# A change to a kernel

A Trainium2 kernel in raw Bass. Each change is traced through the code before it is run; then its result is given, and at the end why.

## The inputs

From the reference program:

~~~python
kernel_name = 'mk_perceiver_d1_seqx_r8_1e314c'
~~~

The reference program's inputs, by name, type and shape:

~~~text
x: float32 [1, 128, 512]
ctx_4096: float32 [1, 2048, 512]
L0_xattn_Wq: float32 [512, 512]
L0_xattn_Wk: float32 [512, 128]
L0_xattn_Wv: float32 [512, 128]
L0_xattn_Wo: float32 [512, 512]
L0_attn_in_proj_w: float32 [18560, 512]
L0_attn_conv_w: float32 [10240, 1, 4]
L0_attn_conv_b: float32 [10240]
L0_attn_dt_bias: float32 [128]
L0_attn_D: float32 [128]
L0_attn_norm_w: float32 [8192]
L0_attn_out_proj_w: float32 [512, 8192]
L0_ffn_W_gate: float32 [512, 8]
L0_ffn_b_gate: float32 [8]
L0_ffn_W_e: float32 [8, 512, 512]
L0_ffn_b_e: float32 [8, 512]
~~~

## The kernel

This version passes the check below. Parts that the changes do not touch are left out, as marked.

~~~python
from contextlib import ExitStack
import concourse.bass as bass
from concourse import mybir
F32 = mybir.dt.float32
BF16 = mybir.dt.bfloat16
F32R = mybir.dt.float32r
ALU = mybir.AluOpType
ACT = mybir.ActivationFunctionType
AX = mybir.AxisListType
P = 128
DM = 512
KC = DM // P
SK = 2048
HD = 16
KVH = 8
REP = 4
NKB = SK // P
KCOLS, QCOLS = SK, REP * P
SLOTS = 3
PAIRS = [(0, 0), (0, 1), (0, 2), (1, 0), (1, 1), (2, 0)]
KROWS = HD * len(PAIRS)
MROWS = 2
WARM = 9
KQ_LOADS = 12 * 16
KQ_EARLY = 12 * 16
KQ_REST = 6 * 16
SCALE = float(HD) ** -0.5
QN = 2
SBANKS = (4, 5, 7)
def score_bank(s, b):
    return SBANKS[(b + 2 * s) % 3]
NG = 8
GH = 16
GB = 8
HB = GB // 2
TAPS = 4
PADW = P + TAPS - 1
GROUP = GB * P
NPAR = 8
DT_MIN, DT_MAX = 0.001, 100.0
CPARTS = 3
NE = 8
EPS = 1e-5
C_ID, C_TRI, C_A, C_COMB, C_LT, C_SEL, C_END = 0, 128, 256, 384, 416, 480, 488
ORDER = (3, 4, 5, 6, 7, 0, 1, 2)
BLO = 32
BROWS = BLO + NE
E_BANK = (0, 1, 2, 3, 4, 5, 0, 1)
def build(nc, d):
    ctx = ExitStack()
    with ctx:
        def sb(name, shape, dt=F32):
            return ctx.enter_context(nc.sbuf_tensor(name, shape, dt))
        def sem(name):
            return ctx.enter_context(nc.semaphore(name))
        res = sb("res", [P, DM])
        xn = sb("xn", [P, DM])
        xT = sb("xT", [P, KC, P])
        cst = sb("cst", [P, C_END])
        identb = sb("identb", [P, P], BF16)
        warm = xT[:, 0:2].rearrange("p k n -> p (k n)").bitcast(BF16)
# ... lines 62 to 73 left out
        small = sb("small", [P, 160])
        be_raw = sb("be_raw", [P, DM])
        be_hl = sb("be_hl", [P, DM], F32R)
        sel = sb("sel", [P, NE, P], F32R)
        ps = ctx.enter_context(nc.psum_tensor("ps", [P, 8, 512], F32))
        ident = cst[:, C_ID:C_ID + P]
        tri = cst[:, C_TRI:C_TRI + P]
        acoef = cst[:, C_A:C_A + P]
        comb = cst[:, C_COMB:C_COMB + 32]
        lower = cst[:, C_LT:C_LT + NE * NE].rearrange("p (e j) -> p e j", e=NE)
        stats = small[:, 0:6]
        mean = small[:, 6:7]
        mv2 = small[:, 6:8]
        vareps = small[:, 8:9]
        rstd = small[:, 9:10]
        neghalf = small[:, 10:11]
        ones1 = small[:, 11:12]
        gvar = small[:, 12:13]
        grstd = small[:, 13:14]
# ... lines 93 to 99 left out
        B = sb("arena_b", [P, 12288])
        with ExitStack() as early:
            wo = early.enter_context(nc.sbuf_tensor("wo", [P, GB * DM], F32))
            bc = early.enter_context(nc.sbuf_tensor("bc", [P, 2048], F32))
            wg = early.enter_context(nc.sbuf_tensor("wg", [P, GB, KC, P], F32))
            wx = early.enter_context(nc.sbuf_tensor("wx", [P, GB, KC, P], F32))
            A = early.enter_context(nc.sbuf_tensor("arena_a", [P, 20480], F32))
        wo_l = sb("wo_low", [P, GB, DM], F32R)
        yw_h = sb("yw_high", [P, GB, P], F32R)
        yw_l = sb("yw_low", [P, GB, P], F32R)
        weg_h = sb("we_high_g", [P, 2, KC, DM], F32R)
        wex_h = sb("we_high_x", [P, 2, KC, DM], F32R)
        wo_h = sb("wo_high", [P, GB, DM], F32R)
        with ExitStack() as early:
            we = early.enter_context(nc.sbuf_tensor("we", [P, NE, KC, DM], F32))
        we_l = sb("we_low", [P, NE, KC, DM], F32R)
        x_h, x_l = yw_h[:, 0:KC], yw_l[:, 0:KC]
        weo_h = wo_h[:, :, :].rearrange("p (s k) n -> p s k n", s=2)
# ... lines 118 to 121 left out
        def carve(arena, sizes):
            at, out = 0, []
            for n in sizes:
                out.append(arena[:, at:at + n])
                at += n
            assert at <= arena.shape[1], (at, arena.shape)
            return out
        woa_s, pvs_s, pb_s, _, ctx_s = carve(A, [KC * DM, KVH * 512, 8 * 512, 2048, 4 * KC * 512])
        ctxT = ctx_s.rearrange("p (t k n) -> p t k n", t=4, k=KC)
        woa = woa_s.rearrange("p (k n) -> p k n", k=KC)
# ... lines 132 to 134 left out
        (wq_s, wk_s, wv_s, sp_s, kq_s, vw_s) = carve(
            B, [KC * DM, KC * P, KC * P, 3 * (KCOLS + QCOLS) // 2, SLOTS * (KCOLS + QCOLS) // 2,
                SLOTS * NKB * 32])
        wq = wq_s.rearrange("p (k n) -> p k n", k=KC)
# ... lines 139 to 142 left out
        vall = bc[:, :].rearrange("p (b h c) -> p b h c", b=NKB, h=KVH)
        vw = vw_s.rearrange("p (s b c) -> p s b c", s=SLOTS, b=NKB)
        csb = wq_s[:, 0:2 * 512].rearrange("p (f n) -> p f n", f=2)
        otok = wq_s[:, 1024:1024 + DM]
        (pre_s, xs_s, xdt_s, em_s, sg_s, xd_s, yg_s, yw_s, cb_s) = carve(
            B, [GB * PADW, 1024, 1024, 2048, 1024, 1024, 1024, 1024, 1024])
# ... lines 149 to 161 left out
        csparts = em_s[:, 8 * P:8 * P + CPARTS * P // 2].bitcast(BF16).rearrange("p (c n) -> p c n", c=CPARTS)
        re_ = B[:, GB * PADW:GB * PADW + 4 * DM].rearrange("p (b n) -> p b n", b=4)
        cmp1 = yg_s[:, 0:64].rearrange("p (e j) -> p e j", e=NE)
        cmp2 = yg_s[:, 64:128].rearrange("p (e j) -> p e j", e=NE)
# ... lines 166 to 169 left out
        ld_we, ld_we0, ld_we12 = sem("ld_we"), sem("ld_we0"), sem("ld_we12")
        be_high, be_ready, wol_last = sem("be_high"), sem("be_ready"), sem("wol_last")
        cs_stored, ld_cs, ld_csconst = sem("cs_stored"), sem("ld_cs"), sem("ld_csconst")
        ld_kq = [sem(f"ld_kq{s}") for s in range(SLOTS)]
# ... lines 174 to 192 left out
        sq_done, sqs_ready, ss_psum, gvar_ready, grstd_ready, yw_ready, o_psum, o_added = map(
            sem, ["sq_done", "sqs_ready", "ss_psum", "gvar_ready", "grstd_ready", "yw_ready", "o_psum", "o_added"])
# ... lines 195 to 197 left out
        lg_psum, gate_step, e_psum, r_ready, e_added = map(
            sem, ["lg_psum", "gate_step", "e_psum", "r_ready", "e_added"])
        halves = (slice(0, DM // 2), slice(DM // 2, DM))
        chunks = [(slice(512 * n, 512 * n + 512), n) for n in range(4)]
        chunks.insert(QN, (slice(KCOLS, KCOLS + QCOLS), 7))
        block = ctx.enter_context(nc.Block())
        @block.sync
        def _(sp):
# ... lines 206 to 209 left out
            sp.dma_start(ctxT[:, 1], d["ctx"][1]).then_inc(ld_ctx[1], 16)
            sp.dma_start(cst[:], d["cst"]).then_inc(ld_cst, 16)
            sp.dma_start(wq, d["wq"]).then_inc(ld_wq, 16)
            for t in range(2, 4):
# ... lines 214 to 216 left out
            for at in (0, BLO):
                sp.dma_start(be_raw[at:at + NE, :], d["be"]).then_inc(ld_be, 16)
            def stack(i, cols, n, first, count, same, done):
                s = i % SLOTS
                rows = slice(HD * i, HD * i + HD)
                for c in range(count):
                    part = first if same else first + c
                    sp.dma_start(kq[HD * (n + c):HD * (n + c + 1), s, cols],
                                 parts[rows, part, cols]).then_inc(done, 16)
            def stack_q(i, done):
                for n, count in ((0, 3), (3, 2), (5, 1)):
                    stack(i, slice(KCOLS, KCOLS + QCOLS), n, 0, count, same=False, done=done)
            def stack_k(i, done, cols=slice(0, KCOLS)):
                for n, part in ((0, 0), (3, 1), (5, 2)):
                    stack(i, cols, n, part, 3 - part, same=True, done=done)
            sp.wait_ge(part1, QN)
            sp.wait_ge(part2, QN)
            sp.wait_ge(part3, QN)
            stack_k(0, ld_kq_early, slice(0, KCOLS // 2))
            sp.wait_ge(part1, QN + 1)
            sp.wait_ge(part2, QN + 1)
# ... lines 238 to 241 left out
            sp.wait_ge(part3, 5)
            stack_k(0, ld_kq[0], slice(KCOLS // 2, KCOLS))
            for i in range(1, SLOTS):
                stack_q(i, ld_kq[i])
                stack_k(i, ld_kq[i])
            sp.dma_start(par[:], d["par"]).then_inc(ld_par, 16)
            sp.dma_start(dtb[:], d["dtb"].to_broadcast([P, P])).then_inc(ld_par, 16)
            sp.dma_start(bgate[:], d["bgate"].to_broadcast([P, NE])).then_inc(ld_par, 16)
            sp.dma_start(woa, d["woa"]).then_inc(ld_woa, 16)
            sp.dma_start(wdt[:], d["wdt"]).then_inc(ld_wdt, 16)
# ... lines 252 to 255 left out
            def load_expert(e, done):
                sp.dma_start(we[:, e], d["we"][e]).then_inc(done, 16)
# ... lines 258 to 261 left out
                stack_k(i, ld_kq[i % SLOTS])
                if i == SLOTS:
                    sp.dma_start(wc_v, d["wbc"][1]).then_inc(ld_wo, 16)
                if i == SLOTS + 1:
                    sp.dma_start(wx[:], d["wx"][0]).then_inc(ld_wx, 16)
                load_expert(i, ld_we)
            sp.wait_ge(proj_psum, 2)
            sp.dma_start(wg[:], d["wg"][0]).then_inc(ld_wg, 16)
            def stack_cs(g):
                sp.dma_start(csl[CPARTS:CPARTS + GH * CPARTS, :],
                             d["cs"][bass.ds(g * GH, GH)].rearrange("h c n -> (h c) n")).then_inc(ld_cs, 16)
                sp.dma_start(csr[0:CPARTS, :].rearrange("c (h n) -> c h n", h=GH),
                             d["cs"][bass.ds(g * GH, GH)].rearrange("h c n -> c h n")).then_inc(ld_cs, 16)
            sp.wait_ge(cs_step, 4)
            sp.dma_start(d["cs"], csparts).then_inc(cs_stored, 16)
            sp.wait_ge(cs_stored, 16)
            sp.wait_ge(ld_csconst, 32)
            stack_cs(0)
            sp.wait_ge(proj_psum, 4)
            sp.dma_start(wo_v, d["wout"][0]).then_inc(ld_wo, 16)
            def reload(g, first=False, last=False):
                if not last:
                    sp.wait_ge(proj_psum, g * 2 + 6)
                    sp.dma_start(wx[:], d["wx"][bass.ds(g + 1, 1)].rearrange("o p b k f -> (o p) b k f")
                                 ).then_inc(ld_wx, 16)
                if not first:
                    sp.wait_ge(o_psum, g)
                    sp.dma_start(wo_v, d["wout"][bass.ds(g, 1)].rearrange("o p b n -> (o p) b n")
                                 ).then_inc(ld_wo, 16)
                if not last:
                    sp.wait_ge(seg_psum, g * 4 + 4)
                    stack_cs(g + 1)
                    sp.wait_ge(gate_psum, g * 2 + 2)
                    sp.dma_start(wg[:], d["wg"][bass.ds(g + 1, 1)].rearrange("o p b k f -> (o p) b k f")
                                 ).then_inc(ld_wg, 16)
            load_expert(0, ld_we0)
            reload(0, first=True)
            with sp.Fori(1, NG - 1) as g:
                reload(g)
            reload(NG - 1, last=True)
            for e in range(1, SLOTS):
                load_expert(e, ld_we12)
            for h in range(2):
                sp.wait_ge(e_added, NE + h)
                sp.dma_start(d["out"][:, DM // 2 * h:DM // 2 * (h + 1)],
                             res[:, DM // 2 * h:DM // 2 * (h + 1)]).then_inc(stored, 16)
            sp.wait_ge(stored, 32)
        @block.gpsimd
        def _(pool):
            fills = [(be_raw[0:BROWS, :], 0.0), (neghalf, -0.5), (ones1, 1.0), (vw[:, :, :, HD:32], 1.0)]
            fills += [(kq[KROWS:KROWS + MROWS, s, 0:KCOLS], 1.0) for s in range(SLOTS)]
            def rstd_of(n):
                pool.wait_ge(ln_step, n * 4 + 3)
                pool.tensor_tensor(rstd, vareps, neghalf, ALU.pow).then_inc(rstd_ready, 1)
            for n, (what, value) in enumerate(fills):
                if n:
                    pool.wait_ge(const_set, n)
                if n == 2:
                    rstd_of(0)
                pool.memset(what, value).then_inc(const_set, 1)
            def v_slot(i, s):
                pool.tensor_copy(vw[:, s, :, 0:HD], vall[:, :, i, :]).then_inc(vslot_ready, 1)
            pool.wait_ge(v_copied, 4)
            for i in range(SLOTS):
                v_slot(i, i)
            for i in range(SLOTS, KVH):
                pool.wait_ge(pv_groups, 4 * (i - SLOTS) + 4)
                v_slot(i, i % SLOTS)
            rstd_of(1)
            def conv_params(n):
                pool.tensor_copy(cpar[:], par[:, bass.ds(n, 1), :].rearrange("p o (b c) -> p (o b) c", c=NPAR)
                                 ).then_inc(cpar_set, 1)
            pool.wait_ge(ld_par, 48)
            def skip_term(g, first=False):
                pool.wait_ge(silu_done, g * 2 + 6)
                if not first:
                    pool.wait_ge(sqs_ready, g)
                dcol = par[:, bass.ds(g + 2, 1), :].rearrange("p o (b c) -> p (o b) c", c=NPAR)[:, :, 5:6]
                pool.tensor_tensor(xd, xs, dcol.to_broadcast([P, GB, P]), ALU.mult).then_inc(xd_ready, 1)
            def norm_weight(g, first=False):
                if not first:
                    pool.wait_ge(o_psum, g)
                for h in range(2):
                    pool.wait_ge(yg_ready, g * 2 + h + 1)
                    wcol = par[:, bass.ds(g + 2, 1), HB * NPAR * h:HB * NPAR * (h + 1)].rearrange(
                        "p o (b c) -> p (o b) c", c=NPAR)[:, :, 6:7]
                    at = slice(HB * h, HB * h + HB)
                    pool.tensor_tensor(yw[:, at], yg[:, at], wcol.to_broadcast([P, HB, P]),
                                       ALU.mult).then_inc(yw_ready, 1)
            def weights_low(g, q):
                pool.wait_ge(woh_ready, g * 4 + (q + 1))
                pool.tensor_tensor(wo_l[:, 2 * q:2 * q + 2], wo_v[:, 2 * q:2 * q + 2],
                                   wo_h[:, 2 * q:2 * q + 2], ALU.subtract).then_inc(wol_ready, 1)
            def group_rstd(g):
                pool.wait_ge(gvar_ready, g + 1)
                pool.tensor_tensor(grstd, gvar, neghalf, ALU.pow).then_inc(grstd_ready, 1)
            def group(g, first=False, last=False):
                if not first:
                    norm_weight(g - 1, first=isinstance(g, int) and g == 1)
                if not first:
                    weights_low(g - 1, 1)
                    weights_low(g - 1, 2)
                    group_rstd(g - 1)
                skip_term(g, first)
                if not last:
                    if not first:
                        pool.wait_ge(conv_step, g * 24 + 72)
                    conv_params(g + 3)
                if not last:
                    weights_low(g, 0)
            group(0, first=True)
            group(1)
            with pool.Fori(2, NG - 1) as g:
                group(g)
            group(NG - 1, last=True)
            norm_weight(NG - 1)
            group_rstd(NG - 1)
            rstd_of(2)
        @block.scalar
        def _(act):
            def second_part(n):
                act.wait_ge(residual, n + 1)
                act.activation(parts[:, 1, chunks[n][0]], resid[:, chunks[n][0]], ACT.Copy).then_inc(part2, 1)
            for n in range(5):
                act.wait_ge(qk_psum, n + 1)
                act.activation(parts[:, 0, chunks[n][0]], ps[:, chunks[n][1], :], ACT.Copy).then_inc(part1, 1)
                second_part(n)
            act.wait_ge(ld_be, 32)
            act.activation(be_hl[0:BROWS, :], be_raw[0:BROWS, :], ACT.Copy).then_inc(be_high, 1)
            for t in range(4):
                act.wait_ge(v_psum, t + 1)
                act.activation(vall[:, t * 4:t * 4 + 4], ps[:, 4 + t % 2, :].rearrange(
                    "p (b h c) -> p b h c", b=4, h=KVH), ACT.Copy).then_inc(v_copied, 1)
            def take_maxima(i, s):
                act.wait_ge(m_rows, i + 1)
                act.activation(kq[KROWS:KROWS + MROWS, s, KCOLS:],
                               ps[KROWS:KROWS + MROWS, score_bank((s + 2) % SLOTS, NKB), :],
                               ACT.Copy).then_inc(m_copied, 1)
            def save_pv(i):
                act.wait_ge(pv_groups, i * 4 + 4)
                act.activation(pvs[:, bass.ds(i, 1)].rearrange("p o n -> p (o n)"), ps[:, 6, :],
                               ACT.Copy).then_inc(pv_saved, 1)
            def attend(i, s, first=False, last=False):
                for b in range(NKB):
                    if b == 2 and not first:
                        save_pv(i - 1)
                    if b == NKB - 1 and not last:
                        take_maxima(i + 1, (s + 1) % SLOTS)
                    act.wait_ge(scores, i * NKB + b + 1)
                    if not first or b >= 8:
                        act.wait_ge(pv_groups, i * 4 + b // 4 - 1)
                    act.activation(pb[:, b % 8], ps[:, score_bank(s, b), :], ACT.Exp, scale=SCALE).then_inc(probs, 1)
            take_maxima(0, 0)
            attend(0, 0, first=True)
            with act.Fori(0, 2) as t:
                for u in range(3):
                    attend(t * 3 + (1 + u), (1 + u) % SLOTS)
            attend(KVH - 1, (KVH - 1) % SLOTS, last=True)
            save_pv(KVH - 1)
            act.wait_ge(dt_step, 2)
            act.activation(ez, nz, ACT.Exp).then_inc(dt_act, 1)
            act.wait_ge(dt_step, 3)
            act.activation(lnz, ez1, ACT.Ln).then_inc(dt_act, 1)
            def take(n, h, banks, cp, free=None):
                act.wait_ge(proj_psum, n * 2 + h + 1)
                if free is not None:
                    act.wait_ge(conv_step, free)
                act.activation(pre[:, HB * h:HB * h + HB, TAPS - 1:],
                               ps[:, banks + h, :].rearrange("p (b n) -> p b n", b=HB),
                               ACT.Copy).then_inc(pre_ready, 1)
                for b in range(HB):
                    act.activation(xs[:, HB * h + b], ps[:, banks + h, P * b:P * b + P], ACT.Identity,
                                   scale=cp[:, HB * h + b, 3:4], bias=cp[:, HB * h + b, 4:5]).then_inc(tap_done, 1)
            def silu(n, h, to):
                act.wait_ge(conv_step, n * 24 + 12 * h + 12)
                act.activation(to[:, HB * h:HB * h + HB], xs[:, HB * h:HB * h + HB],
                               ACT.Silu).then_inc(silu_done, 1)
            act.wait_ge(ld_par, 48)
# ... lines 440 to 446 left out
            def square(g):
                act.wait_ge(yg_ready, g * 2 + 2)
                act.activation(xd, yg, ACT.Square).then_inc(sq_done, 1)
            def weights_high(g, qs):
                act.wait_ge(ld_wo, g * 16 + 32)
                for q in qs:
                    act.activation(wo_h[:, 2 * q:2 * q + 2], wo_v[:, 2 * q:2 * q + 2],
                                   ACT.Copy).then_inc(woh_ready, 1)
            def operand_high(g):
                for h in range(2):
                    act.wait_ge(yw_ready, g * 2 + h + 1)
                    act.activation(yw_h[:, HB * h:HB * h + HB], yw[:, HB * h:HB * h + HB],
                                   ACT.Copy).then_inc(ywh_ready, 1)
            def clamps(g, cs, first=False):
                if first:
                    act.wait_ge(cs_stored, 16)
                else:
                    act.wait_ge(y_psum, g * 2)
                for c in cs:
                    act.wait_ge(seg_psum, g * 4 + c + 1)
                    act.activation(em[:, c], ps[:, 4 + c % 2, :].rearrange("p (h n) -> p h n", h=4),
                                   ACT.Relu, scale=-1.0).then_inc(clamped, 1)
            def decays(g):
                for c in range(4):
                    act.wait_ge(clamped, g * 4 + c + 1)
                    act.activation(em[:, c], em[:, c], ACT.Exp, scale=-1.0).then_inc(decay_done, 1)
            def expert_high(p):
                e = ORDER[p]
                for h in range(2):
                    act.activation(e_high[p][:, 2 * h:2 * h + 2], we[:, e, 2 * h:2 * h + 2],
                                   ACT.Copy).then_inc(weh_ready, 1)
            def group(g, first=False, last=False):
                if not first:
                    operand_high(g - 1)
                    square(g - 1)
                    act.wait_ge(cpar_set, g)
                    act.wait_ge(xtok_psum, g * 2)
                    act.wait_ge(xd_ready, g)
                    for h in range(2):
                        take(g + 2, h, 0, cpar, free=g * 24 + (24 + 12 * (h + 1)))
                        clamps(g, (2 * h, 2 * h + 1))
                else:
                    clamps(g, range(4), first=True)
                for h in range(2):
                    silu(g + 2, h, xs)
                    if last and h == 0:
                        act.wait_ge(ld_we, 16 * (NE - SLOTS))
                        act.wait_ge(proj_psum, NG * 2 + 4)
                        expert_high(0)
                decays(g)
                if not first:
                    act.wait_ge(yg_ready, g * 2)
                for h in range(2):
                    act.wait_ge(gate_psum, g * 2 + h + 1)
                    act.activation(sg[:, HB * h:HB * h + HB],
                                   ps[:, 2 + h, :].rearrange("p (b n) -> p b n", b=HB),
                                   ACT.Silu).then_inc(sg_done, 1)
                    if h == 0:
                        weights_high(g, (0,))
                weights_high(g, (1, 2, 3))
# ... lines 507 to 516 left out
            act.wait_ge(ld_we0, 16)
            act.wait_ge(o_psum, NG)
            for p in (4, 5):
                expert_high(p)
            act.wait_ge(xt_psum, 3)
            act.activation(x_h, ps[:, 6, :].rearrange("p (k n) -> p k n", k=KC), ACT.Copy).then_inc(x_parts, 1)
            act.wait_ge(ld_we12, 32)
            for p in (6, 7):
                expert_high(p)
            def relu(p, cols=slice(0, DM), h=0):
                act.wait_ge(e_psum, p + h + 1)
                if p >= 4:
                    act.wait_ge(e_added, p - 3)
                e = ORDER[p]
                act.activation(re_[:, p % 4, cols], ps[:, E_BANK[p] + h, cols], ACT.Relu,
                               scale=wsel[:, e:e + 1]).then_inc(r_ready, 1)
            act.wait_ge(gate_step, 7)
            for p in range(NE - 1):
                relu(p)
            for h in range(2):
                relu(NE - 1, cols=halves[h], h=h)
        @block.vector
        def _(dve):
            def layer_norm(n):
                dve.bn_stats(stats, res[:]).then_inc(ln_step, 1)
                dve.wait_ge(ln_step, n * 4 + 1)
                dve.bn_aggr(mv2, stats).then_inc(ln_step, 1)
                dve.wait_ge(ln_step, n * 4 + 2)
                dve.tensor_scalar(vareps, small[:, 7:8], EPS, None, ALU.add).then_inc(ln_step, 1)
                dve.wait_ge(rstd_ready, n + 1)
                dve.tensor_scalar(xn[:], res[:], mean, rstd, ALU.subtract, ALU.mult).then_inc(ln_step, 1)
            def take_transposed(n, bank):
                dve.wait_ge(xt_psum, n + 1)
                dve.tensor_copy(xT[:], ps[:, bank, :].rearrange("p (k n) -> p k n", k=KC)).then_inc(xt_copied, 1)
            dve.memset(xT[:, 0:2], 0.0).then_inc(warm_set, 1)
            dve.wait_ge(ld_x, 16)
            layer_norm(0)
            dve.wait_ge(ld_cst, 16)
            dve.tensor_copy(identb[:], ident).then_inc(ident_set, 1)
            take_transposed(0, 6)
            def third_part(n):
                dve.wait_ge(part2, n + 1)
                dve.tensor_tensor(parts[:, 2, chunks[n][0]], resid[:, chunks[n][0]], parts[:, 1, chunks[n][0]],
                                  ALU.subtract).then_inc(part3, 1)
            for n in range(5):
                dve.wait_ge(part1, n + 1)
                dve.tensor_tensor(resid[:, chunks[n][0]], ps[:, chunks[n][1], :], parts[:, 0, chunks[n][0]],
                                  ALU.subtract).then_inc(residual, 1)
                third_part(n)
            dve.tensor_copy(sel[0:BROWS], cst[0:BROWS, C_SEL:C_SEL + NE].unsqueeze(2).to_broadcast([BROWS, NE, P])
                            ).then_inc(be_ready, 1)
            dve.wait_ge(be_high, 1)
            dve.tensor_tensor(be_hl[BLO:BROWS, :], be_raw[BLO:BROWS, :], be_hl[BLO:BROWS, :],
                              ALU.subtract).then_inc(be_ready, 1)
            def maxima(i, first=False):
                for c in range(8):
                    dve.wait_ge(row_scores, i * 8 + c + 1)
                    dve.tensor_reduce(mx[:, c:c + 1], ps[:, 2 * (c % 2):2 * (c % 2) + 2, :],
                                      AX.XY, ALU.max).then_inc(row_maxed, 1)
                dve.wait_ge(row_maxed, i * 8 + 8)
                dve.tensor_reduce(nm, mx.rearrange("p (c r) -> p r c", c=2), AX.X, ALU.max,
                                  negate=True).then_inc(m_step, 1)
                dve.wait_ge(m_step, i * 3 + 1)
                if not first:
                    dve.wait_ge(m_rows, i)
                dve.tensor_copy(mparts[:, :, 0], nm).then_inc(m_step, 1)
                dve.wait_ge(m_step, i * 3 + 2)
                dve.tensor_tensor(mparts[:, :, 1], nm, mparts[:, :, 0], ALU.subtract).then_inc(m_step, 1)
            maxima(0, first=True)
            with dve.Fori(1, KVH) as i:
                maxima(i)
            for f in range(2):
                dve.wait_ge(combined, f + 1)
                dve.tensor_copy(csb[:, f], ps[:, (0, 3)[f], :]).then_inc(comb_copied, 1)
                dve.wait_ge(otr, f + 1)
                by_head = ps[:, 2, :].rearrange("p (r j c) -> p r j c", r=REP, j=4)
                dve.reciprocal(rden[:, 16 * f:16 * f + 16].rearrange("p (n o) -> p n o", o=1),
                               ps[:, 2, :].rearrange("p (n c) -> p n c", c=32)[:, :, HD:HD + 1]
                               ).then_inc(onorm, 1)
                dve.wait_ge(onorm, 2 * f + 1)
                dve.tensor_tensor(
                    otok[:, 256 * f:256 * f + 256].rearrange("p (j r c) -> p r j c", j=4, r=REP),
                    by_head[:, :, :, 0:HD],
                    rden[:, 16 * f:16 * f + 16].rearrange("p (r j) -> p r j", r=REP).unsqueeze(3)
                    .to_broadcast([P, REP, 4, HD]), ALU.mult).then_inc(onorm, 1)
                dve.wait_ge(ot_psum, f + 1)
                dve.tensor_copy(xT[:, 2 * f:2 * f + 2], ps[:, 0, 256 * f:256 * f + 256].rearrange(
                    "p (k n) -> p k n", k=2)).then_inc(ot_copied, 1)
            dve.wait_ge(attn_psum, 1)
            dve.tensor_tensor(res[:], ps[:, 1, :], res[:], ALU.add).then_inc(attn_added, 1)
            dve.wait_ge(attn_added, 1)
            layer_norm(1)
            dve.memset(pre[:, :, 0:TAPS - 1], 0.0)
            take_transposed(1, 6)
            def step(n):
                dve.wait_ge(dt_step, n)
            dve.wait_ge(dt_psum, 1)
            dve.wait_ge(ld_par, 48)
            dve.tensor_tensor(z, ps[:, 7, 0:P], dtb[:], ALU.add).then_inc(dt_step, 1)
# ... lines 616 to 634 left out
            def conv(n, h, cp):
                dve.wait_ge(pre_ready, n * 2 + h + 1)
                for k in reversed(range(TAPS - 1)):
                    for j in range(HB):
                        b = HB * h + j
                        if k == TAPS - 2:
                            dve.wait_ge(tap_done, n * 8 + (b + 1))
                        else:
                            dve.wait_ge(conv_step, n * 24 + (12 * h + HB * (TAPS - 3 - k) + j + 1))
                        dve.scalar_tensor_tensor(xs[:, b], pre[:, b, k:k + P], cp[:, b, k:k + 1],
                                                 xs[:, b], ALU.mult, ALU.add).then_inc(conv_step, 1)
            def cs_parts():
                dve.wait_ge(cs_psum, 1)
                dve.tensor_copy(csparts[:, 0], ps[:, 7, P:2 * P]).then_inc(cs_step, 1)
                dve.wait_ge(cs_step, 1)
                dve.tensor_tensor(csres, ps[:, 7, P:2 * P], csparts[:, 0], ALU.subtract).then_inc(cs_step, 1)
                dve.wait_ge(cs_step, 2)
                dve.tensor_copy(csparts[:, 1], csres).then_inc(cs_step, 1)
                dve.wait_ge(cs_step, 3)
                dve.tensor_tensor(csparts[:, 2], csres, csparts[:, 1], ALU.subtract).then_inc(cs_step, 1)
# ... lines 655 to 659 left out
            def masked_cb():
                for h in range(2):
                    dve.wait_ge(cb_psum, h + 1)
                    dve.tensor_tensor(cbm[:, 4 * h:4 * h + 4],
                                      ps[:, 6 + h, :].rearrange("p (g n) -> p g n", g=4),
                                      tri.unsqueeze(1).to_broadcast([P, 4, P]), ALU.mult).then_inc(cb_ready, 1)
            def gated(g, first=False):
                dve.wait_ge(xd_ready, g + 1)
                if not first:
# ... lines 669 to 671 left out
                for h in range(2):
                    at = slice(HB * h, HB * h + HB)
                    dve.wait_ge(y_psum, g * 2 + h + 1)
                    dve.tensor_tensor(yg[:, at], ps[:, 4 + h, :].rearrange("p (b n) -> p b n", b=HB),
                                      xd[:, at], ALU.add).then_inc(u_done, 1)
                    dve.wait_ge(u_done, g * 2 + h + 1)
                    dve.tensor_tensor(yg[:, at], yg[:, at], sg[:, at], ALU.mult).then_inc(yg_ready, 1)
            def sum_squares(g, first=False):
                dve.wait_ge(sq_done, g + 1)
                if not first:
                    dve.wait_ge(ss_psum, g)
                dve.tensor_reduce(sqs[:], xd.rearrange("p b n -> p n b"), AX.X, ALU.add).then_inc(sqs_ready, 1)
            def operand_low(g):
                for h in range(2):
                    dve.wait_ge(ywh_ready, g * 2 + h + 1)
                    dve.tensor_tensor(yw_l[:, HB * h:HB * h + HB], yw[:, HB * h:HB * h + HB],
                                      yw_h[:, HB * h:HB * h + HB], ALU.subtract).then_inc(ywl_ready, 1)
            def weights_low(g, q, done=wol3_ready, first=3):
                dve.wait_ge(woh_ready, g * 4 + (first + 1))
                at = slice(2 * q, 2 * q + 2)
                dve.tensor_tensor(wo_l[:, at], wo_v[:, at], wo_h[:, at], ALU.subtract).then_inc(done, 1)
            def expert_low(p, hs=(0, 1)):
                e = ORDER[p]
                for h in hs:
                    dve.wait_ge(weh_ready, p * 2 + h + 1)
                    dve.tensor_tensor(we_l[:, e, 2 * h:2 * h + 2], we[:, e, 2 * h:2 * h + 2],
                                      e_high[p][:, 2 * h:2 * h + 2], ALU.subtract).then_inc(wel_ready, 1)
            def group_variance(g):
                dve.wait_ge(ss_psum, g + 1)
                dve.tensor_scalar(gvar, ps[:, 7, 0:1], 1.0 / GROUP, EPS, ALU.mult, ALU.add).then_inc(gvar_ready, 1)
            def add_group(g):
                dve.wait_ge(grstd_ready, g + 1)
                dve.wait_ge(o_psum, g + 1)
                dve.scalar_tensor_tensor(res[:], ps[:, 6, :], grstd, res[:], ALU.mult, ALU.add).then_inc(o_added, 1)
            def times_dt(g):
                for h in range(2):
                    dve.wait_ge(xtok_psum, g * 2 + h + 1)
                    dve.tensor_tensor(
                        xdt[:, GB * h:GB * h + GB], ps[:, h, :].rearrange("p (n c) -> p n c", n=8),
                        dt[:, bass.ds(g * GH + GB * h, GB)].unsqueeze(2).to_broadcast([P, GB, 64]),
                        ALU.mult).then_inc(xdt_ready, 1)
            def group(g, first=False, second=False, last=False):
                if not first:
                    gated(g - 1, first=second)
                    weights_low(g - 1, 3)
                    operand_low(g - 1)
                    sum_squares(g - 1, first=second)
                if first:
                    conv(2, 0, par_v[:, 2])
                    masked_cb()
                    conv(2, 1, par_v[:, 2])
                    dve.wait_ge(cb_ready, 2)
                else:
                    for h in range(2):
                        conv(g + 2, h, cpar)
                    group_variance(g - 1)
                if last:
                    expert_low(0)
                if first:
                    times_dt(g)
                for c in range(4):
                    dve.wait_ge(decay_done, g * 4 + c + 1)
                    dve.tensor_tensor(em[:, c], em[:, c], cbm[:, bass.ds(g, 1)].to_broadcast([P, 4, P]),
                                      ALU.mult).then_inc(em_ready, 1)
                if not first:
                    add_group(g - 1)
                    times_dt(g)
# ... lines 739 to 762 left out
            dve.wait_ge(gate_step, 1)
            lg_j = lg.unsqueeze(1).to_broadcast([P, NE, NE])
            lg_e = lg.unsqueeze(2).to_broadcast([P, NE, NE])
            dve.tensor_tensor(cmp1, lg_j, lg_e, ALU.is_gt).then_inc(gate_step, 1)
            dve.tensor_tensor(cmp2, lg_j, lg_e, ALU.is_equal).then_inc(gate_step, 1)
# ... lines 768 to 774 left out
            dve.tensor_scalar(wsel, rank, 1.5, 0.5, ALU.is_lt, ALU.mult).then_inc(gate_step, 1)
            def add_expert(p, cols=slice(0, DM), h=0):
                dve.wait_ge(r_ready, p + h + 1)
                if p:
                    dve.wait_ge(e_added, p)
                dve.tensor_tensor(res[:, cols], res[:, cols], re_[:, p % 4, cols], ALU.add).then_inc(e_added, 1)
            expert_low(3)
            for p in range(4, NE):
# ... lines 783 to 786 left out
            for h in range(2):
                add_expert(NE - 1, cols=halves[h], h=h)
        @block.tensor
        def _(pe):
            def keep_warm(n, bank):
                for _ in range(n):
                    pe.matmul(ps[:, bank, :], identb[:], csr[:, 0:512], start=True, stop=True)
            def transpose_xn(n, src, bank):
                for k in range(KC):
                    last = pe.transpose(ps[:, bank, P * k:P * k + P], src[:, P * k:P * k + P], ident)
                last.then_inc(xt_psum, 1)
            def project_k(t, ks=range(KC)):
                if t:
                    pe.wait_ge(ld_ctx[t], 16)
                for k in ks:
                    if t == 0 and k % 2 == 0:
                        pe.wait_ge(ld_ctx0[k // 2], 16)
                    last = pe.matmul(ps[:, t, :], wk[:, k], ctxT[:, t, k], start=k == 0, stop=k == KC - 1)
                if ks[-1] == KC - 1:
                    last.then_inc(qk_psum, 1)
# ... lines 807 to 826 left out
            def project_v(t, b):
                if b == 0 and t >= 2:
                    pe.wait_ge(v_copied, t - 1)
                for k in range(KC):
                    last = pe.matmul(ps[:, 4 + t % 2, P * b:P * b + P], ctxT[:, t, k, P * b:P * b + P],
                                     wv[:, k], start=k == 0, stop=k == KC - 1)
                if b == 3:
                    last.then_inc(v_psum, 1)
            def rows(i, s, c, first=False):
                if not first:
                    pe.wait_ge(row_maxed, i * 8 + c - 1)
                r, half = c % REP, c // REP
                for j in range(2):
                    at = 1024 * half + 512 * j
                    last = pe.matmul(ps[:, 2 * (c % 2) + j, :], kq[0:KROWS, s, KCOLS + P * r:KCOLS + P * r + P],
                                     kq[0:KROWS, s, at:at + 512], start=True, stop=True)
                last.then_inc(row_scores, 1)
            def maxima_to_rows(i, s):
                pe.wait_ge(m_step, i * 3 + 3)
                bank = score_bank(s, NKB)
                for r in range(REP):
                    last = pe.matmul(ps[KROWS:KROWS + MROWS, bank, P * r:P * r + P], mparts[:, r], identb[:],
                                     start=True, stop=True, tile_position=(0, KROWS))
                last.then_inc(m_rows, 1)
            def columns(i, s, b, first=False):
                if b == 0:
                    pe.wait_ge(m_copied, i + 1)
                if b > 2:
                    pe.wait_ge(probs, i * NKB + (b - 2))
                elif b < 2 and not first:
                    pe.wait_ge(probs, i * NKB + (b - 1))
                pe.matmul(ps[:, score_bank(s, b), :], kq[0:KROWS + MROWS, s, P * b:P * b + P],
                          kq[0:KROWS + MROWS, s, KCOLS:], start=True, stop=True).then_inc(scores, 1)
            def product(i, s, grp):
                pe.wait_ge(probs, i * NKB + 4 * grp + 4)
                if grp == 0:
                    pe.wait_ge(vslot_ready, i + 1)
                for j in range(4):
                    last = pe.matmul(ps[32 * j:32 * j + 32, 6, :], vw[:, s, 4 * grp + j], pb[:, (4 * grp + j) % 8],
                                     start=grp == 0, stop=grp == 3, tile_position=(0, 32 * j))
                last.then_inc(pv_groups, 1)
# ... lines 868 to 922 left out
            def combine(f, js):
                pe.wait_ge(pv_saved, 4 * f + js[-1] + 1)
                for j in js:
                    last = pe.matmul(ps[32 * j:32 * j + 32, (0, 3)[f], :], comb, pvs[:, 4 * f + j],
                                     start=True, stop=True, tile_position=(0, 32 * j))
                if js[-1] == 3:
                    last.then_inc(combined, 1)
            def by_token(f):
                pe.wait_ge(comb_copied, f + 1)
                if f:
                    pe.wait_ge(onorm, 2)
                for r in range(REP):
                    last = pe.transpose(ps[:, 2, P * r:P * r + P], csb[:, f, P * r:P * r + P], ident)
                last.then_inc(otr, 1)
            def by_feature(f):
                pe.wait_ge(onorm, 2 * f + 2)
                for k in (2 * f, 2 * f + 1):
                    last = pe.transpose(ps[:, 0, P * k:P * k + P], otok[:, P * k:P * k + P], ident)
                last.then_inc(ot_psum, 1)
            def project_attention(f):
                pe.wait_ge(ot_copied, f + 1)
                for k in (2 * f, 2 * f + 1):
                    last = pe.matmul(ps[:, 1, :], xT[:, k], woa[:, k], start=k == 0, stop=k == KC - 1)
                if f:
                    last.then_inc(attn_psum, 1)
            i, s = KVH - 1, (KVH - 1) % SLOTS
            pe.wait_ge(row_maxed, 8 * KVH)
            quarter(i, s, 0, ahead=False)
            combine(0, (0, 1, 2, 3))
            quarter(i, s, 1, ahead=False)
            combine(1, (0, 1, 2))
            by_token(0)
            quarter(i, s, 2, ahead=False)
            by_feature(0)
            quarter(i, s, 3, ahead=False, maxima=False)
            product(i, s, 3)
            pe.wait_ge(ld_woa, 16)
# ... lines 960 to 964 left out
            pe.wait_ge(ld_csconst, 32)
            keep_warm(14, 5)
            pe.wait_ge(ln_step, 8)
            transpose_xn(1, xn, 6)
            keep_warm(4, 5)
            pe.wait_ge(xt_copied, 2)
            pe.wait_ge(ld_wdt, 32)
# ... lines 972 to 974 left out
            def project(w, banks, done, halves=(0, 1)):
                for b in range(HB * halves[0], HB * halves[-1] + HB):
                    for k in range(KC):
                        last = pe.matmul(ps[:, banks + b // HB, P * (b % HB):P * (b % HB) + P],
                                         w[:, b, k], xT[:, k], start=k == 0, stop=k == KC - 1)
                    if b % HB == HB - 1:
                        last.then_inc(done, 1)
# ... lines 982 to 986 left out
            project(wc_v, 2, proj_psum)
            def out_proj(g, first=False, between=None, last_group=False):
                if not first:
                    pe.wait_ge(o_added, g)
                def sum_over_partitions():
                    pe.wait_ge(sqs_ready, g + 1)
                    pe.matmul(ps[:, 7, 0:1], sqs[:], ones1, start=True, stop=True).then_inc(ss_psum, 1)
                for n in range(3):
                    if n == 2 and between is not None:
                        segments(between, (2, 3))
                    if n == 1 and not last_group:
                        sum_over_partitions()
                    for b in range(GB):
                        if n < 2 and b % HB == 0:
                            pe.wait_ge((ywh_ready, ywl_ready)[n], g * 2 + b // HB + 1)
                        if n == 0 and b % 2 == 0:
                            pe.wait_ge(woh_ready, g * 4 + b // 2 + 1)
                        if n == 2 and last_group and b % 2 == 0:
                            pe.wait_ge(wol_last, b // 2 + 1)
                        elif n == 2 and b == 6:
                            pe.wait_ge(wol3_ready, g + 1)
                        elif n == 2 and b % 2 == 0:
                            pe.wait_ge(wol_ready, g * 3 + b // 2 + 1)
                        last = pe.matmul(ps[:, 6, :], (yw_l if n == 1 else yw_h)[:, b],
                                         (wo_l if n == 2 else wo_h)[:, b],
                                         start=n == 0 and b == 0, stop=n == 2 and b == GB - 1)
                last.then_inc(o_psum, 1)
                if last_group:
                    sum_over_partitions()
            def segments(g, cs):
                for c in cs:
                    if c >= 2:
                        pe.wait_ge(clamped, g * 4 + c - 1)
                    pe.matmul(ps[:, 4 + c % 2, :], csl[:], csr[:, 512 * c:512 * c + 512],
                              start=True, stop=True).then_inc(seg_psum, 1)
            def gates(g, first=False, halves=(0, 1)):
                pe.wait_ge(ld_wg, g * 16 + 32)
                if first:
                    pe.wait_ge(tap_done, 16)
                else:
                    pe.wait_ge(sg_done, g * 2)
                project(wg, 2, gate_psum, halves)
            def group(g, first=False, second=False):
                pe.wait_ge(ld_wx, g * 16 + 16)
                if first:
                    pe.wait_ge(tap_done, 8)
                else:
                    pe.wait_ge(xdt_ready, g * 2)
                project(wx, 0, proj_psum)
                if first:
                    pe.wait_ge(ld_cs, 32)
                    segments(g, (0, 1))
                    pe.wait_ge(silu_done, 4)
                    for n in range(NG):
                        last = pe.matmul(ps[:, 6 + n // 4, P * (n % 4):P * (n % 4) + P], bt[:, n], ct[:, n],
                                         start=True, stop=True)
                        if n % 4 == 3:
                            last.then_inc(cb_psum, 1)
                    segments(g, (2, 3))
                    gates(g, first=True, halves=(0,))
                else:
                    pe.wait_ge(u_done, g * 2)
                    pe.wait_ge(ld_cs, g * 32 + 32)
                    segments(g, (0, 1))
                    out_proj(g - 1, first=second, between=g)
                for h in range(2):
                    pe.wait_ge(silu_done, g * 2 + h + 5)
                    for b in range(HB):
                        last = pe.transpose(ps[:, h, P * b:P * b + P], xs[:, HB * h + b], ident)
                    last.then_inc(xtok_psum, 1)
                    if not first:
                        gates(g, halves=(h,))
                if first:
                    gates(g, first=True, halves=(1,))
                pe.wait_ge(em_ready, g * 4 + 4)
                pe.wait_ge(xdt_ready, g * 2 + 2)
                for b in range(GB):
                    for o in range(2):
                        h = 2 * b + o
                        last = pe.matmul(ps[64 * o:64 * o + 64, 4 + b // HB, P * (b % HB):P * (b % HB) + P],
                                         xdt[:, h], em[:, h // 4, h % 4], start=True, stop=True,
                                         tile_position=(0, 64 * o))
                    if b % HB == HB - 1:
                        last.then_inc(y_psum, 1)
            group(0, first=True)
            group(1, second=True)
            with pe.Fori(2, NG) as g:
                group(g)
            keep_warm(13, 0)
            out_proj(NG - 1, last_group=True)
            keep_warm(14, 2)
            pe.wait_ge(ln_step, 12)
            transpose_xn(2, xn, 6)
            keep_warm(4, 2)
            def expert(p, bank, cols=slice(0, DM), h=0):
                e = ORDER[p]
                if p >= 6:
                    pe.wait_ge(r_ready, p - 5 + h)
                pe.matmul(ps[:, bank, cols], sel[0:BROWS, e], be_hl[0:BROWS, cols], start=True, stop=False)
                for n in range(3):
                    for k in range(KC):
                        if n == 0 and k % 2 == 0:
                            pe.wait_ge(weh_ready, p * 2 + k // 2 + 1)
                        if n == 2 and k % 2 == 0:
                            pe.wait_ge(wel_ready, p * 2 + k // 2 + 1)
                        w = we_l[:, e, k, cols] if n == 2 else e_high[p][:, k, cols]
                        if p == 0 and k == 0 and n < 2:
                            pe.wait_ge(x_parts, n + 1)
                        last = pe.matmul(ps[:, bank, cols], (x_l if n == 1 else x_h)[:, k], w,
                                         start=False, stop=n == 2 and k == KC - 1)
                last.then_inc(e_psum, 1)
            pe.wait_ge(be_ready, 2)
            expert(0, E_BANK[0])
            pe.wait_ge(xt_copied, 3)
            for k in range(KC):
                last = pe.matmul(ps[:, 7, 0:NE], xT[:, k], wgate[:, k], start=k == 0, stop=k == KC - 1)
            last.then_inc(lg_psum, 1)
            for p in range(1, NE - 1):
                expert(p, E_BANK[p])
            for h in range(2):
                expert(NE - 1, E_BANK[NE - 1] + h, cols=halves[h], h=h)
def kernel(x, ctx_4096, L0_xattn_Wq, L0_xattn_Wk, L0_xattn_Wv, L0_xattn_Wo, L0_attn_in_proj_w,
           L0_attn_conv_w, L0_attn_conv_b, L0_attn_dt_bias, L0_attn_D, L0_attn_norm_w,
           L0_attn_out_proj_w, L0_ffn_W_gate, L0_ffn_b_gate, L0_ffn_W_e, L0_ffn_b_e):
    import numpy as np
    from ml_dtypes import bfloat16 as bf16
    import concourse.bacc as bacc
    from concourse.bass_utils import run_bass_kernel_spmd
    f = np.float32
    inter = NG * GROUP
    a = {}
    def by_partition(w):
        return w.reshape(KC, P, w.shape[-1]).transpose(1, 0, 2)
    i = np.arange(P)
    cst = np.zeros((P, C_END), f)
    cst[:, C_ID:C_ID + P] = np.eye(P)
    cst[:, C_TRI:C_TRI + P] = i[:, None] <= i[None, :]
    cst[:, C_A:C_A + P] = -(i[None, :] + 1.0)
    cst[:, C_COMB:C_COMB + HD] = (i % 32)[:, None] == np.arange(HD)[None, :]
    cst[:, C_COMB + HD:C_COMB + 32] = ((i % 32) == HD)[:, None]
    cst[:, C_LT:C_SEL] = np.tril(np.ones((NE, NE)), -1).ravel()[None, :]
    for e in range(NE):
        cst[e, C_SEL + e] = cst[BLO + e, C_SEL + e] = 1.0
    a["cst"] = cst
    csl = np.zeros((P, P), bf16)
    csl[:CPARTS] = 1
    csr = np.zeros((P, GH, P), bf16)
    for h in range(GH):
        csr[CPARTS * (h + 1):CPARTS * (h + 2), h] = -1
    a["csl"], a["csr"] = csl, csr.reshape(P, GH * P)
    a["x"] = np.asarray(x).reshape(P, DM)
    a["ctx"] = np.asarray(ctx_4096).reshape(4, 512, KC, P).transpose(0, 3, 2, 1)
    wq = np.asarray(L0_xattn_Wq).reshape(DM, KVH, REP, HD).transpose(0, 2, 1, 3).reshape(DM, DM)
    a["wq"] = by_partition(wq)
    a["wk"] = by_partition(np.asarray(L0_xattn_Wk))
    a["wv"] = by_partition(np.asarray(L0_xattn_Wv))
    a["woa"] = by_partition(np.asarray(L0_xattn_Wo))
    w = np.asarray(L0_attn_in_proj_w)
    def blocks(rows):
        return rows.reshape(-1, GB, P, KC, P).transpose(0, 4, 1, 3, 2)
    a["wg"] = blocks(w[:inter])
    a["wx"] = blocks(w[inter:2 * inter])
    a["wbc"] = blocks(w[2 * inter:2 * inter + 2 * NG * P])
    a["wdt"] = by_partition(w[2 * inter + 2 * NG * P:].T)
    a["wout"] = np.asarray(L0_attn_out_proj_w).reshape(DM, NG, GB, P).transpose(1, 3, 2, 0)
    cols = np.zeros((P, NG + 2, GB, NPAR), f)
    order = list(range(NG, NG + 2)) + list(range(NG))
    cols[..., 0:TAPS] = np.asarray(L0_attn_conv_w).reshape(NG + 2, GB, P, TAPS).transpose(2, 0, 1, 3)[:, order]
    cols[..., 4] = np.asarray(L0_attn_conv_b).reshape(NG + 2, GB, P).transpose(2, 0, 1)[:, order]
    cols[:, 2:, :, 5] = np.repeat(np.asarray(L0_attn_D), 64).reshape(NG, GB, P).transpose(2, 0, 1)
    cols[:, 2:, :, 6] = np.asarray(L0_attn_norm_w).reshape(NG, GB, P).transpose(2, 0, 1)
    a["par"] = cols.reshape(P, NG + 2, GB * NPAR)
    a["dtb"] = np.asarray(L0_attn_dt_bias).reshape(1, P)
    a["bgate"] = np.asarray(L0_ffn_b_gate).reshape(1, NE)
    a["wgate"] = by_partition(np.asarray(L0_ffn_W_gate))
    a["we"] = np.asarray(L0_ffn_W_e).reshape(NE, KC, P, DM).transpose(0, 2, 1, 3)
    a["be"] = np.asarray(L0_ffn_b_e).reshape(NE, DM)
    nc = bacc.Bacc("TRN2", target_bir_lowering=False, num_devices=1, dynamic_dma_scratch_size=1024)
    arrays, d = {}, {}
    for name, v in a.items():
        v = np.ascontiguousarray(v)
        arrays[f"in_{name}"] = v
        d[name] = nc.dram_tensor(f"in_{name}", v.shape, mybir.dt.from_np(v.dtype), kind="ExternalInput").ap()
    d["cs"] = nc.dram_tensor("cs_parts", (P, CPARTS, P), BF16).ap()
    d["out"] = nc.dram_tensor("out", (1, P, DM), F32, kind="ExternalOutput").ap().rearrange("a b c -> (a b) c")
# ... lines 1172 to 1175 left out
~~~

## The check

Each version is built for the chip and then run in the instruction-level simulator with its race detector on. The run must end, and the outputs must be finite and agree with the reference within bounds. A version can fail by a data race, a semaphore race, a deadlock, NaN or inf, wrong values, a read of memory that it has not written, or a refusal by the build. The simulator fills memory that was never written with NaN and refuses most reads of bytes that still belong to an earlier tile. The race detector takes semaphore waits and drains, with what follows from them, as order. Queue order serves between TensorE's matmuls and transposes, except in the row-tile case below; on another engine it does not order a compute instruction's write after an earlier compute instruction's read, whatever the distance. It also counts as data races, when nothing orders them, two engines on one PSUM bank and 32-partition quadrant, reads included; two matmuls from different row tiles of one tiling mode into one bank and quadrant; and two Pool instructions in which different Q7 cores both read or both write the same 16 partitions, the cores being counted from each operand's start partition. A wait on an engine's compute instruction covers its earlier compute instructions. Most reads of SBUF or PSUM bytes last written under another tensor's name are refused, padding included.

## Change 1, to the kernel above

~~~diff
--- before.py
+++ after.py
@@ -308,7 +308,7 @@
             sp.wait_ge(stored, 32)
         @block.gpsimd
         def _(pool):
-            fills = [(be_raw[0:BROWS, :], 0.0), (neghalf, -0.5), (ones1, 1.0), (vw[:, :, :, HD:32], 1.0)]
+            fills = [(be_raw[:], 0.0), (neghalf, -0.5), (ones1, 1.0), (vw[:, :, :, HD:32], 1.0)]
             fills += [(kq[KROWS:KROWS + MROWS, s, 0:KCOLS], 1.0) for s in range(SLOTS)]
             def rstd_of(n):
                 pool.wait_ge(ln_step, n * 4 + 3)
@@ -387,7 +387,7 @@
                 act.activation(parts[:, 0, chunks[n][0]], ps[:, chunks[n][1], :], ACT.Copy).then_inc(part1, 1)
                 second_part(n)
             act.wait_ge(ld_be, 32)
-            act.activation(be_hl[0:BROWS, :], be_raw[0:BROWS, :], ACT.Copy).then_inc(be_high, 1)
+            act.activation(be_hl[:], be_raw[:], ACT.Copy).then_inc(be_high, 1)
             for t in range(4):
                 act.wait_ge(v_psum, t + 1)
                 act.activation(vall[:, t * 4:t * 4 + 4], ps[:, 4 + t % 2, :].rearrange(
@@ -563,7 +563,7 @@
                 dve.tensor_tensor(resid[:, chunks[n][0]], ps[:, chunks[n][1], :], parts[:, 0, chunks[n][0]],
                                   ALU.subtract).then_inc(residual, 1)
                 third_part(n)
-            dve.tensor_copy(sel[0:BROWS], cst[0:BROWS, C_SEL:C_SEL + NE].unsqueeze(2).to_broadcast([BROWS, NE, P])
+            dve.tensor_copy(sel[:], cst[:, C_SEL:C_SEL + NE].unsqueeze(2).to_broadcast([P, NE, P])
                             ).then_inc(be_ready, 1)
             dve.wait_ge(be_high, 1)
             dve.tensor_tensor(be_hl[BLO:BROWS, :], be_raw[BLO:BROWS, :], be_hl[BLO:BROWS, :],
@@ -1074,15 +1074,20 @@
                 group(g)
             keep_warm(13, 0)
             out_proj(NG - 1, last_group=True)
-            keep_warm(14, 2)
+            def bias(p, bank, cols=slice(0, DM)):
+                pe.matmul(ps[:, bank, cols], sel[:, ORDER[p]], be_hl[:, cols], start=True, stop=False)
+            pe.wait_ge(be_ready, 2)
+            for p in range(6):
+                bias(p, E_BANK[p])
+            keep_warm(8, 7)
             pe.wait_ge(ln_step, 12)
             transpose_xn(2, xn, 6)
-            keep_warm(4, 2)
+            keep_warm(4, 7)
             def expert(p, bank, cols=slice(0, DM), h=0):
                 e = ORDER[p]
                 if p >= 6:
                     pe.wait_ge(r_ready, p - 5 + h)
-                pe.matmul(ps[:, bank, cols], sel[0:BROWS, e], be_hl[0:BROWS, cols], start=True, stop=False)
+                    bias(p, bank, cols)
                 for n in range(3):
                     for k in range(KC):
                         if n == 0 and k % 2 == 0:
@@ -1095,7 +1100,6 @@
                         last = pe.matmul(ps[:, bank, cols], (x_l if n == 1 else x_h)[:, k], w,
                                          start=False, stop=n == 2 and k == KC - 1)
                 last.then_inc(e_psum, 1)
-            pe.wait_ge(be_ready, 2)
             expert(0, E_BANK[0])
             pe.wait_ge(xt_copied, 3)
             for k in range(KC):
~~~

### Trace

1. The hunks, in diff order.
 - Pool fill 0: `be_raw[0:BROWS, :]` becomes `be_raw[:]`, 40 to 128 partitions, semaphore `const_set`.
 - ACT copy: `be_hl[:]` from `be_raw[:]`, semaphore `be_high`.
 - DVE copy: `sel[:]` from `cst[:, C_SEL:C_SEL + NE]`, all 128 partitions, `be_ready`.
 - PE tail: `keep_warm(14, 2)` becomes a new `bias` helper, `wait_ge(be_ready, 2)`, six bias matmuls into `E_BANK[0..5]` = banks 0 to 5, then `keep_warm(8, 7)`.
 - `keep_warm(4, 2)` becomes `keep_warm(4, 7)`.
 - `expert`: the bias matmul is issued only for p >= 6, inside the `r_ready` branch.
 - The `be_ready` wait before `expert(0, ...)` is removed; it now stands earlier.

2. Are the widened operands written before they are read? `be_raw` is [P, DM], so the memset covers 128 partitions at legal start 0. The two DMAs fill rows 0:8 and 32:40 and count `ld_be` to 32, on which ACT waits. The statement ordering those DMAs after fill 0 would be in left-out lines near 214-216; the rows they write lie inside the old range, so the widening adds no overlap. ACT writes all of `be_hl` before `be_high`.

3. Does `sel[:]` read anything unwritten? The kernel loads `cst[:]` whole, and DVE passed `wait_ge(ld_cst, 16)` earlier. The host array is zero in the C_SEL columns except rows e and BLO + e. Rows 40 to 127 of `sel` are 0.0 and those of `be_hl` are 0.0, so the K = 128 contraction adds zeros. The DVE subtract still touches only BLO:BROWS after `be_high`. The values of the bias stay the same.

4. Are the operands of the new matmul legal? `sel[:, e]` is [128, 128] F32R, `be_hl[:, cols]` is [128, 512] F32R, and the output is 512 fp32, one bank. `be_ready` reaches 2 through the copy and the subtract, and the wait precedes the first `bias`. The removed wait is therefore replaced by an earlier one on the same queue.

5. Banks 0 and 1: does any reader of group 7 remain when the bias writes land? The last readers are `times_dt(7)` on DVE and the earlier ACT takes. PE passed `wait_ge(xdt_ready, g * 2 + 2)` = 16 before the y matmuls of g = 7. The ACT takes come before the silus, and PE waited `silu_done` up to 7 + 7 + 1 + 5 - 1 = 19 for h = 0 and 20 for h = 1... the formula is `g * 2 + h + 5`, so 19 and 20. `keep_warm(13, 0)` already wrote bank 0 on the same grounds. Closed by these waits.

6. Banks 2 and 3: ACT reads them into `sg` for g = 7. `out_proj(7)` waits `ywh_ready` at 7*2+2 = 16. The sixteenth increment is `operand_high(7)` on ACT, which comes after `group(7)` there; a wait on an engine's compute instruction covers its earlier compute instructions. Both reads are covered.

7. Banks 4 and 5: DVE `gated(7)` reads `ps[:, 4 + h, :]`, then increments `yg_ready` to 15 and 16. Pool `norm_weight(7)` waits on those and increments `yw_ready`, ACT waits on that before `ywh_ready` 15 and 16, and PE waits for 16. That chain orders the bias writes after the reads.

8. Do the accumulating groups survive from the early bias to the expert? The Trainium skill's PSUM page says a start matmul clears bits over its bank and quadrants only. Between bias and experts PE starts in banks 7 and 6 alone (warm-up, transposes, logits). Banks 0 to 5 keep their bits and data, so `start=False` matmuls add. For p = 6, `r_ready` >= 1 frees bank 0. For p = 7, h = 0 waits 2 for bank 1, h = 1 waits 3 for bank 2, and the bias sits behind each wait. Correct.

9. Bank 7: who else uses it at this moment? With `last_group=True`, `out_proj` ends with `sum_over_partitions()`:
 `pe.matmul(ps[:, 7, 0:1], sqs[:], ones1, start=True, stop=True).then_inc(ss_psum, 1)`
 That raises `ss_psum` to 8. The reader is DVE `group_variance`:
 `dve.wait_ge(ss_psum, g + 1)` then `dve.tensor_scalar(gvar, ps[:, 7, 0:1], ...)`.
 The call for g = 7 lies in left-out DVE lines, but Pool's visible `group_rstd(NG - 1)` waits `gvar_ready` >= 8, and the printed increment of `gvar_ready` is that instruction. The read therefore must exist, and it starts only after the sum matmul.

10. Does anything on PE wait for that read before bank 7 is rewritten? The PE order after the sum is: `wait_ge(be_ready, 2)`, six `bias` matmuls, then
 `keep_warm(8, 7)`, which writes `ps[:, 7, :]`, columns 0 to 511, all four quadrants.
 `be_ready` was met early in the kernel and follows nothing in group 7. The biases carry no waits, and `keep_warm` contains none. The first wait behind `gvar` is `pe.wait_ge(ln_step, 12)`, which stands after those eight matmuls.

11. Could an earlier wait cover it by some other chain? PE's waits in `out_proj(7)` are `o_added` 7, `ywh_ready`, `ywl_ready`, `woh_ready`, `wol_last` and `sqs_ready` 8. All were passed before the sum matmul was issued, and the DVE read depends on that matmul's completion, so none of them can follow the read. The warm-up writes and the DVE read are unordered on every schedule.

12. What would the overlap do? It overwrites column 0 of bank 7 with an `identb` by `csr` product, and it is also a TensorE write against a VectorE read in one bank and quadrant, which the PSUM page of the Trainium skill lists as a collision. Six 512-column F32R matmuls stand in between and may delay the write past the read in time. The race detector counts waits and drains as order, so elapsed time closes nothing. The old code warmed bank 2, whose readers were already covered.

13. `keep_warm(4, 7)` comes after `ln_step` 12, which follows `add_group(7)`, `grstd` and `gvar`. It is ordered. The logits later overwrite bank 7 in PE order, and their reader is behind `lg_psum`.

14. Weighing: the widened buffers, bias banks and accumulation all hold. The one fault is certain on every schedule: `keep_warm(8, 7)` against the `gvar` read of `ps[:, 7, 0:1]`. Wrong values could follow only if the timing is unlucky, so the forecast is a data race on bank 7.

Verdict before the run: it fails with a data race (chance of passing: 3 in 100).

### Result

The version failed with a data race.

~~~text
PsumBankConflict: PSUM bank conflict (core 0): DVE READ(ps) and the earlier PE WRITE(ps) both use PSUM bank 7, partitions 0-31, and nothing orders them: the earlier instruction is PE instruction #1611 and engine DVE is only synchronized with PE instructions through #1597.
Prior Instruction I-3431 :  PE Matmult out=[dt.float32@ps_set+3584:[[4096, 128], [1, 512]]] in=[dt.bfloat16@csr_set:[[2048, 128], [1, 512]], dt.bfloat16@identb_set:[[128, 128], [1, 128]]] start_tensor_calc=True stop_tensor_calc=True tile_size=(128, 128) tile_position=(0, 0) 
Current Instruction I-1949 : DVE TensorScalarPtr wait:S[ss_psum]>=8 out=[dt.float32@small_set+12:[[160, 128], [1, 1]]] in=[dt.float32@ps_set+3584:[[4096, 128], [1, 1]], 0.0009765625, 0.00001] op0=AluOpType.mult reverse0=False op1=AluOpType.add reverse1=False apply_transpose=False is_tensor_scalar_addr=False is_scalar_tensor_tensor=False is_tensor_tensor_scan=False negate_second_output=False  update:S[gvar_ready]++1
~~~

## Trying a fix

Steps 9 to 11 found it: the Matmult at `ps_set+3584` (7 * 512), PE #1611, is `keep_warm(8, 7)`; DVE's `gvar` read waits only `ss_psum` 8, synchronized through #1597. Warm-up needs a bank without pending readers: bank 2, before its bias is written, needs no new wait.

~~~diff
--- before.py
+++ after.py
@@ -1075,4 +1075,5 @@
             keep_warm(13, 0)
             out_proj(NG - 1, last_group=True)
+            keep_warm(8, 2)
             def bias(p, bank, cols=slice(0, DM)):
                 pe.matmul(ps[:, bank, cols], sel[:, ORDER[p]], be_hl[:, cols], start=True, stop=False)
@@ -1080,5 +1081,4 @@
             for p in range(6):
                 bias(p, E_BANK[p])
-            keep_warm(8, 7)
             pe.wait_ge(ln_step, 12)
             transpose_xn(2, xn, 6)
~~~

Bank 7 is next written by `keep_warm(4, 7)` behind `ln_step` 12, which follows the `gvar` read. The eight warm-ups use bank 2 where the passing kernel warmed it, and the bias of p = 2 then starts that bank afresh in PE order. No semaphore count changes. What remains is a second fault hidden by the first, in the early bias writes to banks 0 to 5 or in the widened operands; steps 2 to 8 hold, so a pass is likely. Chance of passing: 91 in 100.

The patched version passed the check.

The pass confirms the bank 7 race is gone and no second fault was hidden; the patched version was not run on a chip. The patch cures the fault without adding a wait: the eight warm-ups use bank 2 ahead of its bias, and `keep_warm(4, 7)` stays behind `ln_step` 12. It gives up only their place after the six biases, which now stand last before that wait. The two hunks were tested together.

## Why change 1 failed

The rule, two engines on one PSUM bank and quadrant with nothing ordering them, comes from the message and the check. Before the change both warm-ups wrote bank 2, whose `sg` readers PE had already waited for, and bank 7 was next written only after `ln_step` 12.

A chip has the same hazard: a late DVE read takes the warm-up product as the sum of squares, and a simultaneous one is the PSUM page's collision. Whether it strikes depends on timing (not run).

The trace in hindsight. The forecast before the run of the change was right. Steps 9 to 11 decided it: the sum into bank 7, the reader released by `ss_psum` 8, and no PE wait behind that read before `keep_warm(8, 7)`. Steps 6 and 7 leaned on unprinted calls: `operand_high` and `gated` for group 7. Step 13 and the fix place the `gvar` read before `ln_step` 12, and the calls `add_group(7)` and `layer_norm(2)` behind that are left out too. Step 9 said its `group_variance` call was left out and inferred it from Pool's `gvar_ready` wait; the message prints that read. The result also bears out step 12 for the checker: six intervening biases order nothing. The patched version's pass supports steps 5 to 8 for banks 0 to 5, whose six early biases all stay ahead of the `ln_step` wait, and step 13 for the `keep_warm(4, 7)` that it leaves in place; it leaves the chip's timing open.

To carry over. When warm-up or other filler matmuls are moved to another PSUM bank, find that bank's last reader on another engine and the PE wait that follows the read; a small result matmul issued just before, such as a one-column sum, has a reader too.
